# A change to a kernel

A Trainium2 kernel in Tile for eight cores. Each change is traced through the code before it is run; then its result is given, and at the end why.

## The inputs

From the reference program:

~~~python
kernel_name = 'mk_adaln_d1_jaxref_r4_85f897'
~~~

The reference program's inputs, by name, type and shape, before any split over the cores:

~~~text
L0_attn_x: bfloat16 [1, 2048, 1024]
L0_attn_Wq: bfloat16 [1024, 1024]
L0_attn_Wk: bfloat16 [1024, 256]
L0_attn_Wv: bfloat16 [1024, 256]
L0_attn_Wo: bfloat16 [1024, 1024]
L0_ffn_route_w: bfloat16 [8, 1024]
L0_ffn_A: bfloat16 [8, 16, 1024]
L0_ffn_Bw: bfloat16 [8, 1024, 16]
L0_c: bfloat16 [1, 1024]
L0_wmod: bfloat16 [1024, 6144]
~~~

## The kernel

This version passes the check below.

~~~python
from contextlib import ExitStack
import numpy as np
import concourse.bass as bass
from concourse import mybir
F32 = mybir.dt.float32
BF = mybir.dt.bfloat16
FP16 = mybir.dt.float16
U32 = mybir.dt.uint32
ACT = mybir.ActivationFunctionType
ALU = mybir.AluOpType
AX = mybir.AxisListType
ET = mybir.EngineType
PSUM = bass.MemoryType.PSUM
GROUPS = [list(range(8))]
MESH = ("core_a", "core_b", "hbm")
SCALE = 1.0 / float(np.sqrt(32.0))
STAND = 3.3 / (0.7978845608 * 32.0)
NC = 8
CT = 256
TK = 32
def input_shard_spec():
    return {
        "L0_attn_Wq": (None, MESH),
        "L0_attn_Wk": (None, MESH),
        "L0_attn_Wv": (None, MESH),
    }
def _tables():
    import ml_dtypes
    bf = ml_dtypes.bfloat16
    inv = (1.0 / 500000.0 ** (np.arange(0, 32, 2, dtype=np.float32) / 32)).astype(np.float32)
    fr = np.outer(np.arange(2048, dtype=np.float32), inv).astype(np.float32)
    c, s = np.cos(fr), np.sin(fr)
    cc = np.concatenate([c, c], 1).reshape(16, 128, 32).transpose(1, 0, 2)
    ss = np.concatenate([s, s], 1).reshape(16, 128, 32).transpose(1, 0, 2)
    rope = np.stack([cc, ss], 2).reshape(128, 16 * 2 * 32).astype(np.float16)
    eye = np.eye(128, dtype=np.float32)
    i = np.arange(128)
    pm = 0.25 * np.concatenate([i[:, None] // 4 == i[None, :] // 4, i[:, None] % 32 == i[None, :] % 32], 1)
    pm = np.ascontiguousarray(pm).astype(np.float32)
    cmask = np.where(i[None, :] <= i[:, None], 0.0, -3e38).astype(np.float32)
    iota = np.tile(np.arange(8, dtype=np.float32), (128, 1))
    f32c = np.ascontiguousarray(np.concatenate([eye, cmask, iota], 1)).astype(np.float32)
    km = np.where(i[None, :] < i[:, None], -1e30, 0.0)
    bfc = np.concatenate([km, eye], 1).astype(bf)
    return dict(rope=rope, pm=pm, f32c=f32c, bfc=bfc, eyeh=eye.astype(np.float16))
def kernel(tc, ins, outs):
    nc = tc.nc
    tb = {k: nc.inline_tensor(v, name="k_" + k) for k, v in _tables().items()}
    with ExitStack() as st:
        _body(tc, nc, ins, outs[0], tb, st)
def _after(tc, inst, dep):
    tc.add_manual_dep(inst.ins, dep.ins.name, mybir.DependencyInfo(
        mybir.DependencyClass.Sync, mybir.DependencyReason.DATA), reason="order")
def _body(tc, nc, ins, out, tb, st):
    x = ins["L0_attn_x"]
    cst = st.enter_context(tc.sbuf_pool(name="cst", bufs=1))
    big = st.enter_context(tc.sbuf_pool(name="big", bufs=1))
    wk = st.enter_context(tc.sbuf_pool(name="wk", bufs=3))
    ppool = st.enter_context(tc.sbuf_pool(name="pp", bufs=6))
    ps_s = st.enter_context(tc.tile_pool(name="ps_s", bufs=2, space=PSUM))
    ps_v = st.enter_context(tc.tile_pool(name="ps_v", bufs=1, space=PSUM))
    ps_m = st.enter_context(tc.tile_pool(name="ps_m", bufs=3, space=PSUM))
    def mm(shape, dt, name):
        return ps_m.tile(shape, dt, tag="mm", name=name)
    nc.scalar.preload_act_table_set("natural_log_exp_and_others")
    pid = nc.sync.partition_id()
    cb_ = cst.tile([128, 8], BF, name="c_in")
    nc.scalar.dma_start(out=cb_[:], in_=ins["L0_c"][0, :].rearrange("(p k) -> p k", k=8))
    wm = big.tile([128, 6, 8, 128], BF, name="wm")
    wmv = ins["L0_wmod"].rearrange("(p k) (m c) -> p k m c", k=8, m=6)
    def load_wm(m):
        return nc.sync.dma_start(out=wm[:, m], in_=wmv[:, :, m, bass.ds(pid * 128, 128)])
    xo = big.tile([128, NC, 256], BF, name="xo")
    xv = x[0].rearrange("(c s) (h d) -> h s c d", c=NC, h=4)
    xa = big.tile([128, NC, 256], BF, name="xa")
    xav = x[0].rearrange("(c r t) (h f) -> r (t h) c f", c=NC, r=8, h=4)
    nc.sync.dma_start(out=xa[:, 0, :], in_=xav[bass.ds(pid, 1), :, 0, :].rearrange("o p f -> (o p) f"))
    load_wm(1)
    load_wm(0)
    pmt = cst.tile([128, 2, 128], F32, name="pmt")
    nc.scalar.dma_start(out=pmt[:].rearrange("p a b -> p (a b)"), in_=tb["pm"][:, :])
    idh = cst.tile([128, 128], FP16, name="idh")
    nc.scalar.dma_start(out=idh[:], in_=tb["eyeh"][:, :])
    wqkv = big.tile([128, 8, 192], BF, name="wqkv")
    nc.sync.dma_start(out=wqkv[:, :, 0:128], in_=ins["L0_attn_Wq"].rearrange("(k p) n -> p k n", p=128))
    nc.sync.dma_start(out=wqkv[:, :, 128:160], in_=ins["L0_attn_Wk"].rearrange("(k p) n -> p k n", p=128))
    nc.sync.dma_start(out=wqkv[:, :, 160:192], in_=ins["L0_attn_Wv"].rearrange("(k p) n -> p k n", p=128))
    nc.sync.dma_start(out=xa[:, 1:NC, :], in_=xav[bass.ds(pid, 1), :, 1:NC, :].rearrange("o p c f -> (o p) c f"))
    rope = cst.tile([128, 16, 2, 32], FP16, name="rope")
    nc.sync.dma_start(out=rope[:].rearrange("p t a d -> p (t a d)"), in_=tb["rope"][:, :])
    fc = cst.tile([128, 264], F32, name="fc")
    nc.sync.dma_start(out=fc[:], in_=tb["f32c"][:, :])
    bfc = cst.tile([128, 256], BF, name="bfc")
    nc.sync.dma_start(out=bfc[:], in_=tb["bfc"][:, :])
    eyef, cmask, iota8 = fc[:, 0:128], fc[:, 128:256], fc[:, 256:264]
    kmask, idb = bfc[:, 0:128], bfc[:, 128:256]
    wo = big.tile([128, 8, 1024], BF, name="wo")
    an = big.tile([128, 1024], BF, name="an")
    rn = big.tile([8, 1024], BF, name="rn")
    bwn = big.tile([128, 8, 8, 16], BF, name="bwn")
    def late1(dep):
        for m in (2, 4, 3, 5):
            _after(tc, load_wm(m), dep)
        _after(tc, nc.sync.dma_start(out=an[:], in_=ins["L0_ffn_A"].rearrange("e r d -> (e r) d")), dep)
        _after(tc, nc.sync.dma_start(out=rn[:], in_=ins["L0_ffn_route_w"][:, :]), dep)
    def late2(dep):
        for h in range(4):
            _after(tc, nc.sync.dma_start(out=xo[32 * h:32 * h + 32, :, :], in_=xv[h, bass.ds(pid * TK, TK), :, :]), dep)
        wov = ins["L0_attn_Wo"].rearrange("(k p) n -> p k n", p=128)
        for k in range(0, 8, 2):
            _after(tc, nc.sync.dma_start(out=wo[:, k:k + 2], in_=wov[:, k:k + 2]), dep)
        _after(tc, nc.sync.dma_start(out=bwn[:], in_=ins["L0_ffn_Bw"].rearrange("e (j p) r -> p e j r", p=128)), dep)
    q4s = [big.tile([128, 2, 4, 64], FP16, name=f"q4_{c}") for c in range(NC)]
    k4s = [big.tile([128, 2, 2, 64], FP16, name=f"k4_{c}") for c in range(NC)]
    V = big.tile([128, 16, 33], BF, name="V")
    ones = cst.tile([128, 128], F32, name="ones")
    onesh = cst.tile([1, 128], FP16, name="onesh")
    half = cst.tile([128, 2], F32, name="half")
    Lst = cst.tile([128, NC, 8], F32, name="Lst")
    nc.gpsimd.memset(half[:, 0:1], -0.5)
    nc.gpsimd.memset(half[:, 1:2], 0.5)
    nc.gpsimd.memset(onesh[:], 1.0)
    nc.gpsimd.memset(V[:, :, 32:33], 1.0)
    nc.gpsimd.memset(ones[:], 1.0)
    def init_qk(c):
        nc.gpsimd.memset(q4s[c][:, :, :, 32:64], 0.0)
        nc.gpsimd.memset(k4s[c][:, :, :, 32:33], 1.0)
        nc.gpsimd.memset(k4s[c][:, :, :, 33:64], 0.0)
    kT2 = big.tile([128, 2, 2048], FP16, name="kT2")
    nc.vector.memset(kT2[64:128, 0, :], 0.0)
    nc.vector.memset(kT2[0:64, 1, :], 0.0)
    for c in range(2):
        init_qk(c)
    scs = cst.tile([128, 8, 3], BF, name="scs")
    def silu_c():
        cf = cst.tile([128, 8], F32, name="cf")
        nc.vector.tensor_copy(cf[:], cb_[:])
        ce = cst.tile([128, 8], F32, name="ce")
        nc.scalar.activation(ce[:], cf[:], ACT.Exp, scale=-1.0)
        nc.vector.tensor_scalar(ce[:], ce[:], 1.0, None, op0=ALU.add)
        nc.vector.reciprocal(ce[:], ce[:])
        nc.vector.tensor_tensor(cf[:], cf[:], ce[:], op=ALU.mult)
        res = cst.tile([128, 8], F32, name="res")
        nc.vector.tensor_copy(scs[:, :, 0], cf[:])
        nc.vector.tensor_tensor(res[:], cf[:], scs[:, :, 0], op=ALU.subtract)
        nc.vector.tensor_copy(scs[:, :, 1], res[:])
        nc.vector.tensor_tensor(res[:], res[:], scs[:, :, 1], op=ALU.subtract)
        nc.vector.tensor_copy(scs[:, :, 2], res[:])
    def mods(ms, tag):
        n = len(ms)
        pm = mm([128, n, 3], F32, "pm" + tag)
        for i, m in enumerate(ms):
            for k in range(8):
                nc.tensor.matmul(pm[:, i, :], lhsT=wm[:, m, k, :], rhs=scs[:, k, :],
                                 start=(k == 0), stop=(k == 7))
        mod1 = cst.tile([128, n], F32, name="mod1" + tag)
        nc.vector.tensor_reduce(mod1[:], pm[:], axis=AX.X, op=ALU.add)
        mod = cst.tile([128, 8, n], F32, name="mod" + tag)
        with tc.collective(replica_groups=GROUPS, shared_outs=[mod[:]], sems=1, stream="m" + tag) as cc:
            (recv,) = cc.sems
            inc = cc.remote_dma_broadcast_einops(mod[:], mod1[:], remote_sem=recv, repeat="R p f -> S p R f")
            cc.wait_inc(recv, inc, acquire=[mod[:]])
        return {m: mod[:, :, i] for i, m in enumerate(ms)}
    def ln_stats(srcs, tag, w):
        n = len(srcs)
        st6 = wk.tile([128, n, 6], F32, tag="st6" + tag, name="st6" + tag)
        mv = wk.tile([128, 2, n], F32, tag="mv" + tag, name="mv" + tag)
        for i, src in enumerate(srcs):
            nc.vector.bn_stats(st6[:, i, :], src)
            nc.vector.bn_aggr(mv[:, :, i], st6[:, i, :])
        return mv
    def ln_mean(mv, tag, w):
        n = mv.shape[2]
        pl = mm([128, 2, n], F32, "pl")
        nc.tensor.matmul(pl[:].rearrange("p a n -> p (a n)"), lhsT=pmt[:, w, :], rhs=mv[:].rearrange("p a n -> p (a n)"),
                         start=True, stop=True)
        ms = wk.tile([128, 2, n], F32, tag="ms" + tag, name="ms" + tag)
        nc.vector.tensor_copy(ms[:], pl[:])
        d = wk.tile([128, n], F32, tag="d" + tag, name="d" + tag)
        nc.vector.tensor_tensor(d[:], mv[:, 0, :], ms[:, 0, :], op=ALU.subtract)
        nc.vector.tensor_tensor(d[:], d[:], d[:], op=ALU.mult)
        return ms, d
    def ln_rstd(ms, d, tag, w):
        n = d.shape[1]
        pl2 = mm([128, n], F32, "pl2")
        nc.tensor.matmul(pl2[:], lhsT=pmt[:, w, :], rhs=d[:], start=True, stop=True)
        rs = wk.tile([128, n], F32, tag="rs" + tag, name="rs" + tag)
        nc.vector.scalar_tensor_tensor(rs[:], pl2[:], 1e-5, ms[:, 1, :], op0=ALU.add, op1=ALU.add)
        nc.gpsimd.tensor_tensor(rs[:], rs[:], half[:, 0:1].to_broadcast([128, n]), op=ALU.pow)
        return rs
    def xhat(src, ms, rs, i, tag):
        xh = wk.tile([128, 256], FP16, tag="xh" + tag, name="xh" + tag, bufs=4)
        nc.vector.tensor_scalar(xh[:], src, ms[:, 0, i:i + 1], rs[:, i:i + 1], op0=ALU.subtract, op1=ALU.mult)
        return xh
    def xh_transposed(xh, dst, order):
        pt = mm([128, 2, 128], FP16, "pth")
        for k in range(2):
            nc.tensor.transpose(pt[:, k, :], xh[:, k * 128:(k + 1) * 128], idh[:])
        nc.vector.tensor_copy(dst.rearrange("p (h k) t -> p k h t", h=4),
                              pt[:].rearrange("p k (%s) -> p k h t" % order, h=4))
    gathered = set()
    hTg = [big.tile([128, 8, 8, TK], FP16, name=f"hTg{c}") for c in range(NC)]
    def ln1(cs):
        t = "n%d" % len(cs)
        mv = ln_stats([xa[:, c, :] for c in cs], t, 0)
        yield 3
        ms, d = ln_mean(mv, t, 0)
        yield 2
        rs = ln_rstd(ms, d, t, 0)
        yield 2
        xhs = [xhat(xa[:, c, :], ms, rs, i, "1") for i, c in enumerate(cs)]
        yield 2
        for i, c in enumerate(cs):
            xh = xhs[i]
            hown = big.tile([128, 8, TK], FP16, name=f"hown{c}")
            xh_transposed(xh, hown[:], "t h")
            g = hTg[c]
            with tc.collective(replica_groups=GROUPS, shared_outs=[g[:]], sems=1, stream=f"h{c % 2}") as cc:
                (recv,) = cc.sems
                inc = cc.remote_dma_broadcast_einops(g[:], hown[:], remote_sem=recv, repeat="R p k t -> S p k R t")
                cc.wait_inc(recv, inc, acquire=[g[:]])
            gathered.add(c)
            yield 1
    P = {}
    def prep_post():
        M2 = mods((2, 4, 3, 5), "b")
        def gate(raw, name):
            sg = cst.tile([128, 8], F32, name=name + "_s")
            nc.vector.tensor_scalar(sg[:], raw, 0.0, 2.0, op0=ALU.is_ge, op1=ALU.mult)
            mg = cst.tile([128, 8], F32, name=name + "_m")
            nc.vector.tensor_scalar(mg[:], raw, -1.0, None, op0=ALU.mult)
            nc.vector.tensor_tensor(mg[:], mg[:], raw, op=ALU.max)
            nc.vector.tensor_scalar(mg[:], mg[:], 0.25, None, op0=ALU.max)
            nc.vector.tensor_scalar(sg[:], sg[:], -1.0, None, op0=ALU.add)
            nc.vector.tensor_tensor(mg[:], mg[:], sg[:], op=ALU.mult)
            return mg
        arr = big.tile([128, 8, 136], BF, name="arr")
        pa = mm([128, 8, 128], BF, "pa")
        for k in range(8):
            nc.tensor.transpose(pa[:, k, :], an[:, k * 128:(k + 1) * 128], idb)
        nc.vector.tensor_copy(arr[:, :, 0:128], pa[:])
        yield 1
        pr = mm([128, 8, 8], BF, "pr")
        for k in range(8):
            nc.tensor.transpose(pr[:, k, :], rn[:, k * 128:(k + 1) * 128], idb[0:8, 0:8])
        nc.vector.tensor_copy(arr[:, :, 128:136], pr[:])
        yield 2
        ga = gate(M2[2], "ga")
        gab = big.tile([128, 256], F32, name="gab")
        pg = mm([128, 256], F32, "pg")
        for h in range(4):
            dg = wk.tile([128, 2, 128], F32, tag="dg", name="dg")
            for k in range(2):
                nc.vector.tensor_scalar(dg[:, k, :], eyef, ga[:, h * 2 + k:h * 2 + k + 1], None, op0=ALU.mult)
            yield 2
            nc.tensor.matmul(pg[32 * h:32 * h + 32, :], lhsT=ones[:, 0:32], rhs=dg[:].rearrange("p a b -> p (a b)"),
                             start=True, stop=True, tile_position=(0, 32 * h), skip_group_check=True)
        nc.vector.tensor_copy(gab[:], pg[:])
        yield 1
        cb1 = cst.tile([128, 8], F32, name="cb1")
        nc.vector.tensor_scalar(cb1[:], M2[4], 1.0, None, op0=ALU.add)
        sbh = cst.tile([128, 8], FP16, name="sbh")
        nc.vector.tensor_copy(sbh[:], M2[3])
        ar = big.tile([128, 8, 144], FP16, name="ar")
        rf = wk.tile([128, 8, 8], F32, tag="rf", name="rf")
        nc.vector.tensor_tensor(rf[:], arr[:, :, 128:136], cb1[:].unsqueeze(2).to_broadcast([128, 8, 8]), op=ALU.mult)
        nc.vector.tensor_copy(ar[:, :, 128:136], rf[:])
        nc.vector.tensor_tensor(ar[:, :, 136:144], rf[:], ar[:, :, 128:136], op=ALU.subtract)
        for k in range(8):
            nc.vector.tensor_scalar(ar[:, k, 0:128], arr[:, k, 0:128], cb1[:, k:k + 1], None, op0=ALU.mult)
        yield 1
        pb_ = mm([1, 136], F32, "pbias")
        for k in range(8):
            nc.tensor.matmul(pb_[:], lhsT=sbh[:, k:k + 1], rhs=arr[:, k, :], start=(k == 0), stop=(k == 7))
        abf = cst.tile([1, 136], F32, name="abf")
        nc.vector.tensor_copy(abf[:], pb_[:])
        ab = cst.tile([1, 144], FP16, name="ab")
        nc.vector.tensor_copy(ab[:, 0:136], abf[:])
        nc.vector.tensor_tensor(ab[:, 136:144], abf[:, 128:136], ab[:, 128:136], op=ALU.subtract)
        yield 1
        gb = gate(M2[5], "gb")
        bwr = big.tile([128, 8, 8, 16], BF, name="bwr")
        for j in range(8):
            nc.vector.tensor_scalar(bwr[:, j], bwn[:, :, j, :], gb[:, j:j + 1], None, op0=ALU.mult)
        yield 2
        pb = mm([128, 8, 128], BF, "pb")
        for j in range(8):
            nc.tensor.transpose(pb[:, j, :], bwr[:, j].rearrange("p e r -> p (e r)"), idb)
        bwg = big.tile([128, 1024], BF, name="bwg")
        nc.vector.tensor_copy(bwg[:], pb[:].rearrange("p a b -> p (a b)"))
        P.update(gab=gab, ar=ar, ab=ab, bwg=bwg)
        yield 1
    qT = big.tile([128, 2, 2048], FP16, name="qT")
    wf = big.tile([128, 8, 192], FP16, name="wf")
    wb = cst.tile([1, 192], FP16, name="wb")
    kap = cst.tile([128, 1], F32, name="kap")
    def fold_wqkv(M):
        ca1 = cst.tile([128, 8], F32, name="ca1")
        nc.vector.tensor_scalar(ca1[:], M[1], 1.0, None, op0=ALU.add)
        sah = cst.tile([128, 8], FP16, name="sah")
        nc.vector.tensor_copy(sah[:], M[0])
        for k in range(8):
            nc.vector.tensor_scalar(wf[:, k, :], wqkv[:, k, :], ca1[:, k:k + 1], None, op0=ALU.mult)
        pb = mm([1, 192], F32, "pbq")
        for k in range(8):
            nc.tensor.matmul(pb[:], lhsT=sah[:, k:k + 1], rhs=wqkv[:, k, :], start=(k == 0), stop=(k == 7))
        nc.vector.tensor_copy(wb[:], pb[:])
    def stand_scale():
        sq = cst.tile([128, 8, 32], F32, name="sq")
        nc.vector.tensor_tensor(sq[:], wf[:, :, 128:160], wf[:, :, 128:160], op=ALU.mult)
        s1 = cst.tile([128, 1], F32, name="s1")
        nc.vector.tensor_reduce(s1[:], sq[:].rearrange("p a b -> p (a b)"), axis=AX.X, op=ALU.add)
        pk = mm([128, 1], F32, "pkap")
        nc.tensor.matmul(pk[:], lhsT=ones[:], rhs=s1[:], start=True, stop=True)
        nc.vector.tensor_copy(kap[:], pk[:])
        nc.gpsimd.tensor_tensor(kap[:], kap[:], half[:, 1:2], op=ALU.pow)
        nc.vector.tensor_scalar(kap[:], kap[:], -STAND, None, op0=ALU.mult)
    def exact_block0():
        q4, k4 = q4s[0], k4s[0]
        pt = mm([128, 3, 128], FP16, "pt0")
        for p in range(2):
            nc.tensor.transpose(pt[:, p, :], q4[:, 0, 2 * p:2 * p + 2, :].rearrange("p h d -> p (h d)"), idh[:])
        nc.tensor.transpose(pt[:, 2, :], k4[:, 0].rearrange("p j d -> p (j d)"), idh[:])
        qk0 = wk.tile([128, 3, 128], FP16, tag="qk0", name="qk0")
        nc.vector.tensor_copy(qk0[:], pt[:])
        yield 1
        mx = wk.tile([128, 2, 2], F32, tag="mx", name="mx")
        pdd = [mm([128, 2, 128], F32, "s00") for j in range(2)]
        for p in range(2):
            for j in range(2):
                nc.tensor.matmul(pdd[j][:, p, :], lhsT=qk0[64 * j:64 * j + 32, p, :],
                                 rhs=qk0[64 * j:64 * j + 32, 2, :], start=True, stop=True,
                                 tile_position=(64 * j, 0))
        for j in range(2):
            sm = wk.tile([128, 2, 128], F32, tag="sm", name="sm")
            nc.vector.tensor_tensor(sm[:], pdd[j][:], cmask.unsqueeze(1).to_broadcast([128, 2, 128]), op=ALU.add)
            nc.vector.tensor_reduce(mx[:, :, j], sm[:], axis=AX.X, op=ALU.max)
        nc.vector.tensor_scalar(q4[:, 0, :, 32], mx[:].rearrange("p a j -> p (a j)"), -1.0, None, op0=ALU.mult)
    first_mm = {}
    def qkv(c):
        q4, k4 = q4s[c], k4s[c]
        ps = mm([128, 2, 192], F32, "qkv")
        def rope_of(b0, n):
            bs = slice(b0, b0 + n)
            t0 = c * 2 + b0
            A = wk.tile([128, 2, 5, 32], FP16, tag="rA", name="rA")
            B = wk.tile([128, 2, 5, 32], FP16, tag="rB", name="rB")
            src = ps[:, bs, 0:160].rearrange("p b (h d) -> p b h d", d=32)
            nc.vector.tensor_tensor(A[:, bs], src, rope[:, t0:t0 + n, 0, :].unsqueeze(2).to_broadcast([128, n, 5, 32]), op=ALU.mult)
            nc.vector.tensor_tensor(B[:, bs], src, rope[:, t0:t0 + n, 1, :].unsqueeze(2).to_broadcast([128, n, 5, 32]), op=ALU.mult)
            nc.vector.tensor_tensor(q4[:, bs, :, 0:16], A[:, bs, 0:4, 0:16], B[:, bs, 0:4, 16:32], op=ALU.subtract)
            nc.vector.tensor_tensor(q4[:, bs, :, 16:32], A[:, bs, 0:4, 16:32], B[:, bs, 0:4, 0:16], op=ALU.add)
            def kb(t, lo):
                return t[:, bs, 4:5, lo:lo + 16].to_broadcast([128, n, 2, 16])
            nc.vector.tensor_tensor(k4[:, bs, :, 0:16], kb(A, 0), kb(B, 16), op=ALU.subtract)
            nc.vector.tensor_tensor(k4[:, bs, :, 16:32], kb(A, 16), kb(B, 0), op=ALU.add)
            nc.vector.tensor_copy(V[:, t0:t0 + n, 0:32], ps[:, bs, 160:192])
        def stand_of(b0, n):
            l1 = wk.tile([128, 2, 4], F32, tag="l1", name="l1")
            nc.vector.tensor_reduce(l1[:, b0:b0 + n], q4[:, b0:b0 + n, :, 0:32], axis=AX.X, op=ALU.add,
                                    apply_absolute_value=True)
            nc.vector.tensor_scalar(q4[:, b0:b0 + n, :, 32], l1[:, b0:b0 + n], kap[:, 0:1], None, op0=ALU.mult)
        for b in range(2):
            for k in range(8):
                i = nc.tensor.matmul(ps[:, b, :],
                                     lhsT=hTg[c][:, k, 4 * b:4 * b + 4, :].rearrange("p r t -> p (r t)"),
                                     rhs=wf[:, k, :], start=(k == 0), stop=False)
                if c not in first_mm:
                    first_mm[c] = i
                if k % 2 == 1 and k < 7:
                    yield 1
            nc.tensor.matmul(ps[:, b, :], lhsT=onesh[0:1, :], rhs=wb[:], start=False, stop=True)
            if c == 0:
                rope_of(b, 1)
                if b == 1:
                    stand_of(1, 1)
                    yield 2
                    yield from exact_block0()
            elif b == 1:
                rope_of(0, 2)
                stand_of(0, 2)
            yield 1
        yield 4
        pq = mm([128, 3, 256], FP16, "pq")
        for b in range(2):
            for p in range(2):
                nc.tensor.transpose(pq[:, p, b * 128:(b + 1) * 128],
                                    q4[:, b, 2 * p:2 * p + 2, :].rearrange("p h d -> p (h d)"), idh[:])
            nc.tensor.transpose(pq[:, 2, b * 128:(b + 1) * 128], k4[:, b].rearrange("p j d -> p (j d)"), idh[:])
        nc.vector.tensor_copy(kT2[0:64, 0, c * CT:(c + 1) * CT], pq[0:64, 2, :])
        nc.vector.tensor_copy(kT2[64:128, 1, c * CT:(c + 1) * CT], pq[64:128, 2, :])
        nc.vector.tensor_copy(qT[:, :, c * CT:(c + 1) * CT], pq[:, 0:2, :])
        yield 1
    ctx = {}
    cgs = {}
    def emit_S(stp):
        c, kb = stp["k"]
        off = max(0, kb - 2 * c) * 128
        s = ps_s.tile([128, 2, 2, CT], F32, tag="s", name="s")
        diag = kb >= 2 * c
        for j in range(2):
            if diag:
                nc.tensor.matmul(s[:, j, :, off:off + 128], lhsT=idb, rhs=kmask.unsqueeze(1).to_broadcast([128, 2, 128]),
                                 start=True, stop=False, skip_group_check=True)
            nc.tensor.matmul(s[:, j, :, off:], lhsT=kT2[:, j, kb * 128:(kb + 1) * 128],
                             rhs=qT[:, :, c * CT + off:(c + 1) * CT],
                             start=not diag, stop=True, skip_group_check=True)
        Pt = ppool.tile([128, 2, 2, CT], BF, tag="P", name="P")
        nc.scalar.activation(Pt[:, :, :, off:], s[:, :, :, off:], ACT.Exp, scale=SCALE)
        stp["P"] = Pt
    def emit_PV(stp):
        c, kb = stp["k"]
        if kb == 0:
            ctx[c] = ps_v.tile([128, 2, 2, 2, 33], F32, tag="pv", name="pv")
        pv = ctx[c]
        Pt = stp["P"]
        for j in range(2):
            for p in range(2):
                for b in range(max(0, kb - 2 * c), 2):
                    nc.tensor.matmul(pv[:, j, p, b, :], lhsT=Pt[:, j, p, b * 128:(b + 1) * 128], rhs=V[:, kb, :],
                                     start=(kb == 0 and j == 0 and b == 0 and p == 0), stop=(kb == 2 * c + b),
                                     skip_group_check=True)
        if kb < 2 * c + 1:
            return
        ctxn = wk.tile([128, 2, 2, 2, 32], BF, tag="ctxn", name="ctxn")
        L = Lst[:, c, :].rearrange("p (j q b) -> p j q b", j=2, q=2)
        nc.vector.tensor_copy(L, pv[:, :, :, :, 32])
        rc = wk.tile([128, 2, 2, 2], F32, tag="rc", name="rc")
        nc.vector.reciprocal(rc[:], L)
        for j in range(2):
            nc.vector.tensor_tensor(ctxn[:, :, :, j, :].rearrange("t b p d -> t p b d"), pv[:, j, :, :, 0:32],
                                    rc[:, j].unsqueeze(3).to_broadcast([128, 2, 2, 32]), op=ALU.mult)
        ctx[c] = ctxn
    def send_ctx(c):
        ctxn = ctx[c]
        pc = mm([128, CT], BF, "pc")
        for b in range(2):
            nc.tensor.transpose(pc[:, b * 128:(b + 1) * 128], ctxn[:, b].rearrange("p a b d -> p (a b d)"), idb)
        ctxT = wk.tile([128, 8, TK], BF, tag="ctxT", name="ctxT")
        nc.vector.tensor_copy(ctxT[:].rearrange("p s t -> p (s t)"), pc[:])
        cg = big.tile([128, 8, TK], BF, name=f"cg{c}")
        with tc.collective(replica_groups=GROUPS, shared_outs=[cg[:]], sems=1, stream=f"a{c % 2}") as cc:
            (recv,) = cc.sems
            inc = cc.remote_dma_broadcast_einops(cg[:], ctxT[:], remote_sem=recv, rearrange="R p S t -> S p R t")
            cc.wait_inc(recv, inc, acquire=[cg[:]])
        cgs[c] = cg
    def post(c):
        cg = cgs[c]
        gab, ar, ab, bwg = P["gab"], P["ar"], P["ab"], P["bwg"]
        w = mm([128, 256], F32, "w")
        for r in range(8):
            for n in range(4):
                nc.tensor.matmul(w[32 * n:32 * n + 32, :], lhsT=cg[:, r, :], rhs=wo[:, r, n * 256:(n + 1) * 256],
                                 start=(r == 0), stop=(r == 7), tile_position=(0, 32 * n), skip_group_check=True)
            if r == 3:
                yield 1
        x1 = wk.tile([128, 256], F32, tag="x1", name="x1")
        nc.vector.tensor_tensor(x1[:], w[:], gab[:], op=ALU.mult)
        nc.vector.tensor_tensor(x1[:], x1[:], xo[:, c, :], op=ALU.add)
        mv = ln_stats([x1[:]], "2", 1)
        yield 3
        ms, d = ln_mean(mv, "2", 1)
        yield 2
        rs = ln_rstd(ms, d, "2", 1)
        xh = xhat(x1[:], ms, rs, 0, "2")
        yield 3
        h2 = wk.tile([128, 8, TK], FP16, tag="h2", name="h2")
        xh_transposed(xh, h2[:], "h t")
        yield 2
        pr = mm([TK, 144], F32, "pr2")
        for k in range(8):
            nc.tensor.matmul(pr[:], lhsT=h2[:, k, :], rhs=ar[:, k, :], start=(k == 0), stop=False)
        nc.tensor.matmul(pr[:], lhsT=onesh[0:1, 0:TK], rhs=ab[:], start=False, stop=True)
        lg = wk.tile([TK, 16], F32, tag="lg", name="lg")
        nc.vector.tensor_copy(lg[:], pr[:, 128:144])
        nc.vector.tensor_tensor(lg[:, 0:8], lg[:, 0:8], lg[:, 8:16], op=ALU.add)
        m8 = wk.tile([TK, 8], F32, tag="m8", name="m8")
        nc.vector.max(m8[:], lg[:, 0:8])
        i8 = wk.tile([TK, 8], U32, tag="i8", name="i8")
        nc.vector.max_index(i8[:], m8[:], lg[:, 0:8])
        ix = wk.tile([TK, 1], F32, tag="ix", name="ix")
        nc.vector.tensor_copy(ix[:], i8[:, 0:1])
        rw = wk.tile([TK, 8], F32, tag="rw", name="rw")
        nc.vector.tensor_scalar(rw[:], iota8[0:TK], ix[:, 0:1], m8[:, 0:1], op0=ALU.is_equal, op1=ALU.mult)
        wh = wk.tile([TK, 8, 16], BF, tag="wh", name="wh")
        nc.vector.tensor_tensor(wh[:], pr[:, 0:128].rearrange("p (e r) -> p e r", r=16),
                                rw[:].unsqueeze(2).to_broadcast([TK, 8, 16]), op=ALU.mult)
        yield 4
        pw = mm([128, TK], BF, "pw")
        nc.tensor.transpose(pw[:], wh[:].rearrange("p e r -> p (e r)"), idb[0:TK, 0:TK])
        whT = wk.tile([128, TK], BF, tag="whT", name="whT")
        nc.vector.tensor_copy(whT[:], pw[:])
        yield 2
        po = mm([128, 256], F32, "po")
        for n in range(4):
            nc.tensor.matmul(po[32 * n:32 * n + 32, :], lhsT=whT[:], rhs=bwg[:, n * 256:(n + 1) * 256],
                             start=True, stop=True, tile_position=(0, 32 * n), skip_group_check=True)
        x2 = wk.tile([128, 256], BF, tag="x2", name="x2")
        nc.vector.tensor_tensor(x2[:], po[:], x1[:], op=ALU.add)
        og = big.tile([128, 8, 256], BF, name=f"og{c % 4}", tag=f"og{c % 4}")
        with tc.collective(replica_groups=GROUPS, shared_outs=[og[:]], sems=1, stream=f"o{c % 2}") as cc:
            (recv,) = cc.sems
            inc = cc.remote_dma_broadcast_einops(og[:], x2[:], remote_sem=recv, repeat="R p f -> S p R f")
            cc.wait_inc(recv, inc, acquire=[og[:]])
        for h in range(4):
            eng = nc.scalar if (c == NC - 1 and h % 2) else nc.sync
            eng.dma_start(out=out[0, c * CT:(c + 1) * CT, h * 256:(h + 1) * 256].rearrange("(r t) d -> t r d", t=TK),
                          in_=og[32 * h:32 * h + 32])
        yield 1
    def run(*gens):
        for g in gens:
            for _ in g:
                pass
    l0 = ln1([0])
    next(l0)
    silu_c()
    next(l0)
    next(l0)
    next(l0)
    M1 = mods((0, 1), "a")
    run(l0)
    fold_wqkv(M1)
    stand_scale()
    for c in range(2, NC):
        init_qk(c)
    junk = ps_v.tile([128, 512], F32, tag="pv", name="junk")
    for _ in range(10):
        nc.tensor.matmul(junk[:], lhsT=idh[:], rhs=wf[:, 0:2, :].rearrange("p a b -> p (a b)"), start=True, stop=True)             if False else nc.tensor.matmul(junk[:, 0:384], lhsT=idb, rhs=wqkv[:, 0:2, :].rearrange("p a b -> p (a b)"),
                                           start=True, stop=True)
    steps = [dict(k=(c, kb)) for c in range(NC) for kb in range(2 * c + 2)]
    tasks = [("l1", lambda: ln1([1, 2, 3])), ("q0", lambda: qkv(0)), ("q1", lambda: qkv(1)),
             ("l4", lambda: ln1([4, 5, 6, 7])), ("q2", lambda: qkv(2)), ("q3", lambda: qkv(3)),
             ("pp", prep_post), ("q4", lambda: qkv(4)), ("p0", lambda: post(0)), ("q5", lambda: qkv(5)),
             ("p1", lambda: post(1)), ("p2", lambda: post(2)), ("q6", lambda: qkv(6)), ("p3", lambda: post(3)),
             ("q7", lambda: qkv(7)), ("p4", lambda: post(4)), ("p5", lambda: post(5)), ("p6", lambda: post(6))]
    sent = {}
    done = set()
    active = []
    LA = 2
    pe = [0.0]
    mm0 = nc.tensor.matmul
    def startable(name, i):
        if name[0] == "q":
            return int(name[1:]) in gathered
        if name[0] == "p" and name != "pp":
            return "pp" in done and sent.get(int(name[1:]), 10 ** 6) + 4 <= i
        return True
    def cost():
        return 0
    def advance(a, i):
        try:
            a[2] = i + next(a[1])
        except StopIteration:
            active.remove(a)
            done.add(a[0])
    def fill(i, budget):
        n = 0
        while n < budget:
            k = 0
            while k < len(tasks) and len(active) < 3:
                if startable(tasks[k][0], i):
                    nm, f = tasks.pop(k)
                    active.append([nm, f(), i])
                else:
                    k += 1
                    if k > 2:
                        break
            a = next((a for a in active if a[2] <= i), None)
            if a is None:
                return
            advance(a, i)
            n += 1
    def force(name):
        if name[0] == "q" and int(name[1:]) not in gathered:
            force("l1" if int(name[1:]) < 4 else "l4")
        while name not in done:
            a = next((a for a in active if a[0] == name), None)
            if a is None:
                k = next(k for k, t in enumerate(tasks) if t[0] == name)
                nm, f = tasks.pop(k)
                a = [nm, f(), 0]
                active.append(a)
            advance(a, 0)
    for i in range(-14, 0):
        fill(i, 2)
    late1(first_mm[0])
    emitted = 0
    for i, s in enumerate(steps):
        c = s["k"][0]
        while emitted < min(len(steps), i + 1 + LA):
            force("q%d" % steps[emitted]["k"][0])
            if steps[emitted]["k"] == (3, 0):
                late2(first_mm[3])
            emit_S(steps[emitted])
            emitted += 1
        fill(i, 2)
        emit_PV(s)
        if i + 1 == len(steps) or steps[i + 1]["k"][0] != c:
            send_ctx(c)
            sent[c] = i
    while active or tasks:
        force((active[0][0] if active else tasks[0][0]))
    run(post(NC - 1))
~~~

## The check

Each version is built for the chip and then run in the instruction-level simulator with its race detector on. The run must end, and the outputs must be finite and agree with the reference within bounds. A version can fail by a data race, a semaphore race, a deadlock, NaN or inf, wrong values, a read of memory that it has not written, or a refusal by the build. The simulator fills memory that was never written with NaN and refuses most reads of bytes that still belong to an earlier tile. Tile gives a tile its slot at its first write; tiles of one tag take their slots in the order in which the code first writes them, while other ready work may be reordered; a deadlock over slots is found when the kernel is built. The race detector takes semaphore waits and drains, with what follows from them, as order. Queue order serves between TensorE's matmuls and transposes, except in the row-tile case below; on another engine it does not order a compute instruction's write after an earlier compute instruction's read, whatever the distance. It also counts as data races, when nothing orders them, two engines on one PSUM bank and 32-partition quadrant, reads included; two matmuls from different row tiles of one tiling mode into one bank and quadrant; and two Pool instructions in which different Q7 cores both read or both write the same 16 partitions, the cores being counted from each operand's start partition. A wait on an engine's compute instruction covers its earlier compute instructions. Most reads of SBUF or PSUM bytes last written under another tensor's name are refused, padding included.

## Change 1, to the kernel above

~~~diff
--- before.py
+++ after.py
@@ -189,7 +189,7 @@
         nc.gpsimd.tensor_tensor(rs[:], rs[:], half[:, 0:1].to_broadcast([128, n]), op=ALU.pow)
         return rs
     def xhat(src, ms, rs, i, tag):
-        xh = wk.tile([128, 256], FP16, tag="xh" + tag, name="xh" + tag, bufs=4)
+        xh = wk.tile([128, 256], FP16, tag="xh" + tag, name="xh" + tag, bufs=8 if tag == "1" else 2)
         nc.vector.tensor_scalar(xh[:], src, ms[:, 0, i:i + 1], rs[:, i:i + 1], op0=ALU.subtract, op1=ALU.mult)
         return xh
     def xh_transposed(xh, dst, order):
@@ -511,6 +511,7 @@
         for g in gens:
             for _ in g:
                 pass
+    st.enter_context(tc.manual_schedule(engines={ET.PE, ET.Activation, ET.DVE, ET.Pool, ET.SP}))
     l0 = ln1([0])
     next(l0)
     silu_c()
~~~

### Trace

1. The diff, hunk by hunk.
 - `xhat`: the `bufs` of tag `xh1` goes from 4 to 8 and that of `xh2` from 4 to 2. Each tile is 256 FP16 = 512 B per partition.
 - `tc.manual_schedule(engines={PE, Activation, DVE, Pool, SP})` is entered on `st` before `l0`. From there the five engines appear to keep the order in which the code writes their instructions. It touches every slot wait, among them `mm` (3 slots), `s` (2), `pv` (1), and the `wk` tags.

2. Space: before 4+4 slots of 512 B, now 8+2, so +1 KiB. Large tiles come to about 190 KiB of roughly 208 KiB usable. Growth is small; closed.

3. Does `xh1` suffice under fixed order? `ln1([0])` writes one, `ln1([1,2,3])` three, `ln1([4..7])` four: eight in all, eight slots. No `xh1` write ever waits.

4. Does `xh2` with 2 slots hold? Each `post` writes one and reads it an advance later. Three posts active could put a third DVE write ahead of the first's PE transposes, which would be a wait, and a cycle only if PE needs later DVE work first. Left open, because an earlier place decides.

5. Which tiles of tag `mm` live across a yield? `qkv`'s `ps` (first matmul at advance 1, last read in `rope_of` at advance 8), `prep_post`'s `pg` (first matmul after the fourth resume, read by `gab` after h=3), and `post`'s `w`. `send_ctx` asks for `pc` from the same three slots. Question: can three be held when `pc` is first written?

6. `fill` from i=-14. Active [l1,q0,l4]; at most two advances a step, each generator at most once per step.
 - l1 advances at -14,-11,-9,-7,-5,-4,-3 and stops at -2.
 - q0 reaches its eleventh advance at -3.
 - l4 advances at -13,-10,-8,-6,-2,-1.
 - q1 starts at -2 and has its first advance at -1.
 Only one long holder at a time here, plus short tiles.

7. i=0: `force("q0")` and `force("q1")` finish them. Then active is [l4,q2,q3]; l4 and q2 advance. i=1: l4, q2; `send_ctx(0)` with only q2's `ps` held: fine. i=2: l4 stops, pp joins, q2 advances. i=3: q2, q3 (q3's `ps` begins).

8. i=4: index 6 is (2,0), so q2 is forced to its end and q4 joins: [q3,pp,q4].
 - i=4: q3 a2, pp a1 (`mods`, `pa`).
 - i=5: q3 a3, pp a2 (`pr`); `send_ctx(1)` with one held.
 - i=6: q3 a4, q4 a1 (q4's `ps` begins).
 - i=7: q3 a5, pp a3 (first `dg`, `yield 2`).
 - i=8: q3 a6, q4 a2.
 - i=9: q3 a7, pp a4: matmul h=0 writes `pg`. Held: q3, q4, `pg`, three of three.

9. i=10: index 12 is (3,0). `force("q3")`: advance 8 runs `rope_of`, which frees q3's `ps`; `pq` then takes that slot and frees it. This closes. In `fill(10,2)`, p0 is not startable (`"pp" in done` is false) and q5 is (7 is already gathered), so active is [pp,q4,q5]. pp is due at 11; q4 a3, then q5 a1: q5's first matmul takes the third slot. Held: `pg`, q4, q5.

10. i=11: pp a5 issues h=1 and stops at the yield for h=2; q4 a4 ends its b=0. Step 11 is (2,5), c's last, so `send_ctx(2)` follows: `pc = mm([128, CT], BF, "pc")`, first written by `nc.tensor.transpose(pc[:, ...` on PE. What frees a slot?
 - `pg`: `nc.vector.tensor_copy(gab[:], pg[:])`, after PE matmuls h=2 and h=3, written later.
 - q4: its b=1 matmuls, written later on PE, then `rope_of`.
 - q5: the rest of b=0 and b=1, later on PE.
 Every release needs a PE instruction that stands behind the transpose. With PE in code order the transpose waits on work behind itself.

11. Can another slot help? PSUM has 8 banks: `s` takes 2×2, `pv` 1, `mm` 3, so eight are spoken for, as the Trainium skill's PSUM page counts 8 of 2 KiB. Without the fixed order the matmuls of `pg` or q4, ready already, could go ahead of the transpose; that freedom is what the added line takes away for PE.

12. Collectives: each core sends before `wait_inc` in the same code order, so no cross-core cycle shows. `late1` and `late2` depend on earlier matmuls.

13. Weighing: the slot cycle at `pc` for c=2 is certain if the added line holds PE to code order, and is met when the kernel is built, before any `xh2` question. The definition of `manual_schedule` is not printed; its name and engine set carry that reading. The forecast is a slot deadlock.

Verdict before the run: it deadlocks (chance of passing: 10 in 100).

### Result

The version deadlocked.

~~~text
concourse.bass_interp.DeadlockException: Deadlock detected!
Tile pc_954 (needed by I-955, InstMatmult from kernel.py::438) is waiting for a slot of tag 'mm' of pool 'ps_m' (bufs=3); all of that tag's slots are held by pg_828, qkv_800, qkv_921.
If the tiles on a line above must be live at the same time, raise bufs= for their tag or give some of them another tag.
Core 0, ins I-956, InstMatmult from kernel.py::438 deadlocked waiting for instruction I-955, InstMatmult from kernel.py::438 to start in instruction I-956
Core 0, ins I-958, InstTensorCopy from kernel.py::440 deadlocked waiting for instruction I-956, InstMatmult from kernel.py::438 to complete in instruction I-958
Core 0, ins I-958, InstTensorCopy from kernel.py::440 deadlocked waiting for instruction I-955, InstMatmult from kernel.py::438 to complete in instruction I-958
Core 0, ins I-962, InstRemoteDMABroadcastHostgenTriggerAnt from kernel.py::444 deadlocked waiting for instruction I-958, InstTensorCopy from kernel.py::440 to complete in instruction I-962
Core 0, ins I-963, InstRemoteWaitInc from kernel.py::445 deadlocked waiting for instruction I-962, InstRemoteDMABroadcastHostgenTriggerAnt from kernel.py::444 to complete in instruction I-963
Core 0, ins I-965, InstMatmult from kernel.py::405 deadlocked waiting for instruction I-956, InstMatmult from kernel.py::438 to start in instruction I-965
Core 0, ins I-966, InstMatmult from kernel.py::405 deadlocked waiting for instruction I-965, InstMatmult from kernel.py::405 to start in instruction I-966
Core 0, ins I-968, InstActivation from kernel.py::409 deadlocked waiting for instruction I-965, InstMatmult from kernel.py::405 to complete in instruction I-968
Core 0, ins I-968, InstActivation from kernel.py::409 deadlocked waiting for instruction I-966, InstMatmult from kernel.py::405 to complete in instruction I-968
Core 0, ins I-969, InstMatmult from kernel.py::365 deadlocke
~~~

## Trying a fix

Step 10 found it: `pc_954`, needed by I-955 at line 438, is `send_ctx(2)`'s tile; holders `pg_828`, `qkv_800`, `qkv_921` are `prep_post`'s, q4's and q5's. Ending `pg`'s life across `yield 2`, one quadrant copied per resume, leaves a slot while keeping the fixed order.

~~~diff
--- before.py
+++ after.py
@@ -248,5 +248,4 @@
         ga = gate(M2[2], "ga")
         gab = big.tile([128, 256], F32, name="gab")
-        pg = mm([128, 256], F32, "pg")
         for h in range(4):
             dg = wk.tile([128, 2, 128], F32, tag="dg", name="dg")
@@ -254,7 +253,8 @@
                 nc.vector.tensor_scalar(dg[:, k, :], eyef, ga[:, h * 2 + k:h * 2 + k + 1], None, op0=ALU.mult)
             yield 2
+            pg = mm([128, 256], F32, "pg")
             nc.tensor.matmul(pg[32 * h:32 * h + 32, :], lhsT=ones[:, 0:32], rhs=dg[:].rearrange("p a b -> p (a b)"),
                              start=True, stop=True, tile_position=(0, 32 * h), skip_group_check=True)
-        nc.vector.tensor_copy(gab[:], pg[:])
+            nc.vector.tensor_copy(gab[32 * h:32 * h + 32, :], pg[32 * h:32 * h + 32, :])
         yield 1
         cb1 = cst.tile([128, 8], F32, name="cb1")
~~~

Each `pg` is written and read within one resume, and no yield moves. Recounted, at most two `mm` tiles then live across yields: q2 with q3, q3 with q4, q4 with q5, later q7 with p4's `w`. `xh2` peaks at two (p0 and p1; p2 writes at i=34, after p1's transposes at i=32). PSUM stays at eight banks. The remaining risk is a hidden wait between engines around the collectives, so a pass is likely. Chance of passing: 85 in 100.

The patched version passed the check.

The pass confirms that `pc` gets a slot under the fixed order, with both parts of the change kept; it tests neither the recounts of `mm` and `xh2` nor, since it was not run there, a chip. The patch cures the fault for the check. It gives up the single copy into `gab` for four. `qkv`'s `ps` and `post`'s `w` still cross yields, so another pacing could fill the slots again.

## Why change 1 failed

The rule is the check's: a tile gets its slot at its first write, in code order per tag. With PE held to code order, a first write by PE must find a slot whose release needs no later PE work. The effect of `tc.manual_schedule(...)` is not printed; the message's PE instructions waiting for earlier ones "to start" show it. The earlier kernel had the same tiles, but ready matmuls could go ahead of the waiting transpose.

On a chip. The build stops while the instructions are being ordered, so no program exists and nothing reaches a chip.

The trace in hindsight. The forecast of a slot deadlock was right. Steps 8 to 10 decided it, and they hold: the message names the three holders they count. Step 13 rested on the unprinted meaning of `manual_schedule`, which the PE waits settle. Step 4 was left open; the patched version keeps 2 slots for `xh2` and passes, so that doubt comes to no cycle with this pacing. Step 2's space figure is an estimate, and nothing turned on it.

To carry over. When a fixed instruction order is added to a kernel whose tiles share slots, walk the code order and count the tiles of each tag still open; a new first write must find a slot whose release does not need, directly or through another engine, that write itself or work held behind it.
